# A change to a kernel

A Trainium2 kernel in raw Bass. Each change is traced through the code before it is run; then its result is given, and at the end why.

## The inputs

From the reference program:

~~~python
kernel_name = 'mk_decoder_postln_d1_seqx_r4_cc5b64'
~~~

The reference program's inputs, by name, type and shape:

~~~text
x: float32 [2, 1024, 256]
ctx_1024: float32 [2, 64, 256]
itok_BxSx64_0_2047: int32 [2, 1024, 64]
L0_attn_Wq: float32 [256, 128]
L0_attn_Wk: float32 [256, 128]
L0_attn_Wv: float32 [256, 256]
L0_attn_Wgk1: float32 [256, 16]
L0_attn_Wgk2: float32 [16, 128]
L0_attn_bgk2: float32 [128]
L0_attn_Wg: float32 [256, 256]
L0_attn_gnw: float32 [16]
L0_attn_Wo: float32 [256, 256]
L0_xattn_W_q: float32 [256, 256]
L0_xattn_W_kv_down: float32 [128, 256]
L0_xattn_W_kv_up: float32 [512, 128]
L0_xattn_W_out: float32 [256, 256]
L0_ffn_ln1_g: float32 [256]
L0_ffn_ln1_b: float32 [256]
L0_ffn_ln2_g: float32 [256]
L0_ffn_ln2_b: float32 [256]
L0_ffn_Wq: float32 [256, 256]
L0_ffn_bq: float32 [256]
L0_ffn_Wk: float32 [256, 256]
L0_ffn_bk: float32 [256]
L0_ffn_Wv: float32 [256, 256]
L0_ffn_bv: float32 [256]
L0_ffn_Wo: float32 [256, 256]
L0_ffn_bo: float32 [256]
L0_ffn_Wr: float32 [256, 8]
L0_ffn_br: float32 [8]
L0_ffn_e_w1: float32 [8, 256, 1024]
L0_ffn_e_b1: float32 [8, 1024]
L0_ffn_e_w2: float32 [8, 1024, 256]
L0_ffn_e_b2: float32 [8, 256]
~~~

## The kernel

This version passes the check below. Parts that the changes do not touch are left out, as marked.

~~~python
import itertools
from contextlib import ExitStack
import concourse.bass as bass
from concourse import mybir
F32 = mybir.dt.float32
F32R = mybir.dt.float32r
BF16 = mybir.dt.bfloat16
I32 = mybir.dt.int32
ALU = mybir.AluOpType
ACT = mybir.ActivationFunctionType
AX = mybir.AxisListType
P = 128
B = 2
T = 1024
N = B * T
D = 256
KD = D // P
H = 16
# ... lines 19 to 22 left out
BLK = 512
NB = N // BLK
TB = BLK // P
# ... lines 26 to 35 left out
    def __init__(self, sem, names, before=()):
        self.sem, self.names, self.before = sem, list(names), ["start", *before]
        assert len(set(self.names)) == len(self.names)
    def at(self, name, i=0):
        if name in self.before:
            return self.before.index(name) + 1
        return len(self.before) + i * len(self.names) + self.names.index(name) + 1
    def rounds(self, i):
        return len(self.before) + i * len(self.names)
class Kernel:
# ... lines 46 to 49 left out
    def sb(self, ctx, name, shape, dt=F32, side=None):
        return ctx.enter_context(self.nc.sbuf_tensor(name, shape, dt, side=side))
    def sem(self, name):
        return self.top.enter_context(self.nc.semaphore(name))
    def steps(self, name, names, before=()):
        return Steps(self.sem(name), names, before)
# ... lines 56 to 58 left out
            self.PS = self.top.enter_context(nc.psum_tensor("PS", [P, 8, BLK], F32))
            self.X = self.sb(self.top, "X", [P, NT, D])
            self.ident = self.sb(self.top, "ident", [P, P])
# ... lines 62 to 66 left out
            self.V = self.sb(r, "V", [P, NT, H, HD], side="right")
# ... lines 68 to 117 left out
        sb = lambda n, s, dt=F32: self.sb(c, n, s, dt)
        self.Wvp = sb("Wvp", [P, 2, KD, 2, P], F32R)
        self.headsum = sb("headsum", [P, 32])
        late = lambda h: self.V[:, h * (NT // 2):(h + 1) * (NT // 2), :, :].rearrange("p t h d -> p t (h d)")
        self.O, self.G = [sb("O", [P, NT // B, D]), late(0)], [sb("G", [P, NT // B, D]), late(1)]
        self.QT, self.KT, self.decay = sb("QT", [P, N]), sb("KT", [P, T]), sb("decay", [P, N])
        self.vT = sb("vT", [P, 2, T])
    def front(self, c):
        nc, a, PS, X, ident, G, R = self.nc, self.a, self.PS, self.X, self.ident, self.G, self.headsum
        XTp, Wvp, QT, KT, decay, O = self.XTp, self.Wvp, self.QT, self.KT, self.decay, self.O
        sb = lambda n, s, dt=F32: self.sb(c, n, s, dt)
        RQ, RS = 7, 6
        qh = sb("qh", [P, RQ, T])
        vparts, Wgp = self.vparts, self.Wgp
        OT = sb("OT", [P, T])
        hot = sb("c_hot", [P, RS, T], BF16)
# ... lines 134 to 146 left out
        upT = decay[:, 0:2 * D]
        downT, ctxT = (decay[:, 2 * D + x * KD * P:2 * D + (x + 1) * KD * P].rearrange("p (k n) -> p k n", k=KD) for x in range(2))
        ckv = self.L[:, 0, 0:2, :].rearrange("p t c -> p (t c)")
# ... lines 150 to 157 stand in the diff
        s_wl, s_wqk, s_gk, s_wv, s_wg, s_wo = (self.sem("g_" + n) for n in ("wl", "wqk", "gk", "wv", "wg", "wo"))
        C = self.steps("g_c", ["zero", "zeror", "eps", "ident", "r1", "r2"])
        S = self.steps("g_pe", ["T0", "T1", "low0a", "low0b", "z0", "k0", "q0", "idx", "G0", "T2", "G1", "T3", "k1", "low1", "z1", "q1", "G2", "G3",
                                "wqo", "udc", "ckv", "kv"])
        A = self.steps("g_act", ["wl", "x0", "x1", "wv", "low0a", "wqk", "low0b", "wg", "abs0", "exp0", "ln0", "decay0", "q0", "idx", "G0", "x2", "G1", "x3", "k1", "low1",
                                 "z1", "abs1", "exp1", "ln1", "k1b", "decay1", "q1", "G2", "G3", "wqo", "udc", "wo", "ckv", "khi"])
# ... lines 164 to 170 stand in the diff
        wide = lambda b0: PS[:, b0:b0 + 2, :].rearrange("p b n -> p (b n)")
# ... lines 172 to 178 stand in the diff
        def output(e, jj):
            e.wait_ge(s_h, jj + 1)
            if jj % HD == 0:
                e.wait_ge(A.sem, A.at(f"q{jj // HD}"))
            e.tensor_tensor(qh[:, jj % RQ, :], qh[:, jj % RQ, :], QT[:, batch(jj // HD)], ALU.mult).then_inc(s_qh, 1)
        with nc.Block() as block:
            @block.sync
            def _(e):
# ... lines 187 to 193 left out
                for jj in range(NJ):
# ... lines 195 to 198 left out
                    e.dma_start(self.vring[:, jj % VR, :], self.vT[j:P:DK, n % 2, :].unsqueeze(1).broadcast_to((H, DK, T))).then_inc(s_vb[jj % VR], 16)
            @block.gpsimd
            def _(e):
                e.sem_inc(C.sem, 1)
                e.memset(ident[:, :], 0.0).then_inc(C.sem, 1)
# ... lines 204 to 217 left out
                def indicator(n):
                    e.wait_ge(s_cnt, (n - RS) // 4 + 1)
                    e.tensor_scalar(hot[:, n % RS, :], self.idxT[:, :], float(context(n)), 0.5, ALU.is_ge, ALU.subtract).then_inc(s_hot, 1)
# ... lines 221 to 245 stand in the diff
                e.sem_inc(self.S1.sem, 1)
                e.sem_inc(self.c_cnt.sem, 1)
# ... lines 248 to 254 left out
                def low(i, b0):
                    for half in range(2):
                        e.wait_ge(V.sem, V.at("x3" if i else f"x{half}"))
                        last = project(Wlp, half, PS[0:LOW, b0 + half, :])
                        if half or not i:
                            last.then_inc(S.sem, 1)
                def gate(b0):
                    for half in range(2):
                        last = e.matmul(PS[:, b0 + half, :], Wgk2[:, :], lowT[:, half * BLK:(half + 1) * BLK], start=True, stop=True)
                    last.then_inc(S.sem, 1)
                def both(w, b0):
                    for half in range(2):
                        last = project(w, half, PS[:, b0 + half, :])
                    last.then_inc(S.sem, 1)
                def output_gates(k, b0):
# ... lines 270 to 275 left out
                    last.then_inc(S.sem, 1)
# ... lines 277 to 284 left out
                        last.then_inc(s_vt, 1)
                def sums(q):
# ... lines 287 to 300 stand in the diff
                        for r in range(KD):
                            last = e.transpose(PS[:, bank, (k * KD + r) * P:(k * KD + r + 1) * P], x[:, r, k * P:(k + 1) * P], ident[:, :])
                    return last
                def counts(u):
                    e.wait_ge(s_sg, len(of_scalar(0, min(4 * u + 4, NCTX + 1))))
                    if of_pool(4 * u + 4):
                        e.wait_ge(s_hot, len(of_pool(4 * u + 4)))
                    for b in range(2):
                        cols = slice(b * BLK, (b + 1) * BLK)
                        for k in range(4 if u < 16 else 0):
                            n = 4 * u + k
                            w = self.win2[:, 16 - u:48 - u] if n in pooled else self.win[:, 16 - u:48 - u] if u else self.win[:, 64:96]
                            last = e.matmul(PS[32 * k:32 * k + 32, 6 + b, :], w, hot[:, n % RS, cols], start=u == 0, stop=False, skip_group_check=True)
                        for k in range(1, 4) if u == 0 else (4,) if u == 16 else ():
                            last = e.matmul(PS[32 * k - 32:32 * k, 6 + b, :], self.win[:, 96:128], hot[:, (4 * u + k % 4) % RS, cols],
                                            start=False, stop=False, skip_group_check=True)
                    last.then_inc(s_cnt, 1)
                e.wait_ge(C.sem, C.at("ident"))
# ... lines 319 to 321 left out
                for k in range(2):
                    e.wait_ge(s_x[k], 16)
                    self.transposes(e, X, k, (2 * k, 2 * k + 1)).then_inc(S.sem, 1)
# ... lines 325 to 370 left out
                e.wait_ge(s_tok, 4)
# ... lines 372 to 379 left out
                e.wait_ge(s_tok, 6)
# ... lines 381 to 388 left out
                e.wait_ge(s_tok, 8)
# ... lines 390 to 395 left out
                e.wait_ge(s_tok, 10)
                output_gates(3, 4)
                counts(11)
                e.wait_ge(A.sem, A.at("G3"))
                e.wait_ge(self.s_cw, 16 * 5)
                weights_turned(self.wq, 4)
# ... lines 402 to 407 stand in the diff
                    for k in range(KD):
                        last = e.transpose(PS[:, 5, (KD * x + k) * P:(KD * x + k + 1) * P], src[:, 0, k * P:(k + 1) * P], ident[:, :])
                last.then_inc(S.sem, 1)
# ... lines 411 to 413 left out
                e.wait_ge(s_tok, 12)
                for kt in range(KD):
                    last = e.matmul(PS[:, 4, 0:P], downT[:, kt, :], ctxT[:, kt, :], start=kt == 0, stop=kt == KD - 1)
                last.then_inc(S.sem, 1)
# ... lines 418 to 438 stand in the diff
                    last = e.transpose(PS[:, 6 + t // 4, (t % 4) * P:(t % 4 + 1) * P], self.cntT[:, t * P:(t + 1) * P], ident[:, :])
                last.then_inc(self.c_cnt.sem, 1)
                turn(6)
# ... lines 442 to 459 stand in the diff
                e.sem_inc(self.V1.sem, 1)
                e.sem_inc(self.VC.sem, 1)
                e.sem_inc(self.VL.sem, 1)
# ... lines 463 to 466 left out
                def x_lo(k, b0):
                    e.wait_ge(A.sem, A.at(f"x{k}"))
                    e.tensor_tensor(XTp[1][:, :, block_cols(k)], PS[:, b0:b0 + 2, :], XTp[0][:, :, block_cols(k)].bitcast(F32), ALU.subtract).then_inc(V.sem, 1)
                def log_sigmoid(i):
                    e.wait_ge(A.sem, A.at(f"ln{i}"))
                    if i == 0:
                        e.wait_ge(V.sem, V.at("zmin0"))
                        e.tensor_tensor(z[:, :], z[:, :], decay[:, batch(0)], ALU.subtract).then_inc(V.sem, 1)
                        return
                    e.scalar_tensor_tensor(out=z[:, :], in0=z[:, :], scalar=0.0, in1=decay[:, batch(i)], op0=ALU.min, op1=ALU.subtract).then_inc(V.sem, 1)
                def product(jj):
# ... lines 478 to 480 left out
                    if jj == 0:
                        e.wait_ge(S.sem, S.at("k0"))
                    elif jj == HD:
                        e.wait_ge(A.sem, A.at("k1b"))
                    e.tensor_tensor(wide(0), self.vring[:, jj % VR, :], wide(2), ALU.mult).then_inc(s_kv, 1)
                def state(jj):
                    e.wait_ge(s_kv, jj + 1)
                    if jj % HD == 0:
                        e.wait_ge(A.sem, A.at(f"decay{jj // HD}"))
# ... lines 490 to 495 stand in the diff
                x_lo(1, 2)
                src = lambda g: Wv.rearrange("p k (h g j) -> p k g h j", g=2, j=DK)[:, :, g, :, :]
# ... lines 498 to 505 left out
                e.wait_ge(self.s_i, 16 * B)
# ... lines 507 to 514 left out
                e.tensor_copy(self.vT[:, 0, :], wide(vt_banks(0))).then_inc(s_hi, 1)
                e.wait_ge(A.sem, A.at("abs0"))
                e.tensor_scalar(z[:, :], wide(4), bgk2[:, 0:1], 0.0, ALU.add, ALU.min).then_inc(V.sem, 1)
                log_sigmoid(0)
                W, VC, VL = self.cWq, self.VC, self.VL
                product(0)
                for jj in range(NJ):
# ... lines 522 to 529 stand in the diff
                        x_lo(3, 6)
                    elif jj == 14:
# ... lines 532 to 550 stand in the diff
                        for b in range(B):
                            last = e.tensor_tensor(Vblk[:, b, :, :, :].rearrange("p a c d -> p a (c d)"),
                                                   PS[:, 4, b * D:(b + 1) * D].rearrange("p (a n) -> p a n", a=H // 2),
                                                   self.half[:, :, :].rearrange("p c d -> p (c d)").unsqueeze(1).broadcast_to((P, H // 2, 2 * HD)), ALU.mult)
# ... lines 555 to 565 stand in the diff
                self.c_x_parts(e, 0)
                e.wait_ge(self.AL.sem, self.AL.at("ln"))
                e.wait_ge(VL.sem, VL.at("none"))
                by = lambda x, b: x.rearrange("p t (k b r) -> p t k b r", k=4, b=B)[:, :, :, b, :]
                for b in range(B):
                    last = e.scalar_tensor_tensor(out=self.L[:, b, :, :].rearrange("p t (k r) -> p t k r", k=4), in0=by(none, b), scalar=-MASKED,
                                                  in1=by(lc, b), op0=ALU.mult, op1=ALU.add)
# ... lines 573 to 579 stand in the diff
                load(Wl, "Wgk1", s_wl)
                load(Wv, "Wv", s_wv)
                e.dma_start(Wgk2[:, :], a["L0_attn_Wgk2"]).then_inc(s_gk, 16)
# ... lines 583 to 588 left out
                e.sem_inc(self.AC.sem, 1)
                e.sem_inc(self.AL.sem, 1)
                for m in range(2):
                    e.sem_inc(self.OA[m].sem, 1)
                def x_hi(k, b0):
                    e.wait_ge(S.sem, S.at(f"T{k}"))
                    e.activation(XTp[0][:, :, block_cols(k)], PS[:, b0:b0 + 2, :], ACT.Copy).then_inc(A.sem, 1)
                def gate(i, b0):
                    e.wait_ge(S.sem, S.at(f"z{i}"))
                    if i == 0:
                        e.wait_ge(s_gk, 16 * 2)
                        e.activation(decay[:, batch(0)], wide(b0), ACT.Abs, bias=bgk2[:, 0:1]).then_inc(A.sem, 1)
                        return
                    e.wait_ge(A.sem, A.at("decay0"))
                    e.activation(z[:, :], wide(b0), ACT.Identity, bias=bgk2[:, 0:1]).then_inc(A.sem, 1)
                    e.wait_ge(A.sem, A.at(f"z{i}"))
                    e.activation(decay[:, batch(i)], z[:, :], ACT.Abs).then_inc(A.sem, 1)
                def gate_exp(i):
                    e.wait_ge(A.sem, A.at(f"abs{i}"))
                    e.activation(decay[:, batch(i)], decay[:, batch(i)], ACT.Exp, scale=-1.0).then_inc(A.sem, 1)
                def gate_ln(i):
                    e.wait_ge(A.sem, A.at(f"exp{i}"))
                    e.activation(decay[:, batch(i)], decay[:, batch(i)], ACT.Ln, bias=1.0).then_inc(A.sem, 1)
                def gate_decay(i):
                    e.wait_ge(V.sem, V.at(f"u{i}"))
                    e.activation(decay[:, batch(i)], z[:, :], ACT.Exp, scale=1.0 / 16.0).then_inc(A.sem, 1)
                def queries(i, b0):
                    e.wait_ge(S.sem, S.at(f"q{i}"))
                    e.activation(QT[:, batch(i)], wide(b0), ACT.Copy, scale=DK ** -0.5).then_inc(A.sem, 1)
                def silu(k, b0):
                    e.wait_ge(S.sem, S.at(f"G{k}"))
                    e.activation(self.out_tiles(G, k), self.pair_banks(b0), ACT.Silu).then_inc(A.sem, 1)
                def values_copy(n):
# ... lines 622 to 624 left out
                    e.activation(self.vT[:, n % 2, :], wide(vt_banks(n)), ACT.Copy).then_inc(s_hi, 1)
                def sums_out(q, half):
                    cols = slice(half * BLK, (half + 1) * BLK)
# ... lines 628 to 638 stand in the diff
                            e.wait_ge(s_cnt, (n - RS) // 4 + 1)
                        c = context(n) if n < NCTX else NCTX
                        e.activation(hot[:, n % RS, :], self.idxT[:, :], ACT.Sign, bias=self.cid[:, c:c + 1], scale=2.0).then_inc(s_sg, 1)
                def low_copy(half):
                    cols = slice(half * BLK, (half + 1) * BLK)
                    e.wait_ge(S.sem, S.at(f"low0{'ab'[half]}"))
                    e.activation(lowT[:, cols], PS[0:LOW, 4 + half, :], ACT.Copy).then_inc(A.sem, 1)
# ... lines 646 to 666 left out
                e.wait_ge(S.sem, S.at("idx"))
                e.activation(self.idxT[:, :], wide(4), ACT.Copy).then_inc(A.sem, 1)
# ... lines 669 to 689 left out
                e.wait_ge(S.sem, S.at("low1"))
# ... lines 691 to 711 left out
                e.activation(wide(2), KT[:, :], ACT.Copy).then_inc(A.sem, 1)
# ... lines 713 to 720 left out
                tokens(3, 0)
                signs(38, 39)
                tokens(3, 1)
# ... lines 724 to 729 stand in the diff
                sums_out(4, 0)
                signs(45, 46)
                sums_out(4, 1)
                tokens(4, 0)
# ... lines 734 to 745 stand in the diff
                e.activation(upT, PS[:, 4, :], ACT.Copy)
                e.activation(decay[:, 2 * D:4 * D], PS[:, 5, :], ACT.Copy).then_inc(A.sem, 1)
                e.wait_ge(s_wo, 16 * (1 + P // HD))
                e.activation(self.Wo[:, :, :], self.Wo[:, :, :], ACT.Copy, scale=gnw[:, 0:1]).then_inc(A.sem, 1)
                signs(51, 53)
                sums_out(5, 0)
                signs(53, 54)
                sums_out(5, 1)
                tokens(5, 0)
                signs(54, 55)
                tokens(5, 1)
                signs(55, 56)
                e.wait_ge(S.sem, S.at("ckv"))
                e.activation(ckv, PS[:, 4, 0:P], ACT.Copy)
                e.activation(ckv2, PS[:, 4, 0:P].rearrange("p (b c) -> p b c", b=B).unsqueeze(2).broadcast_to((P, B, 2, NCTX)),
# ... lines 761 to 794 stand in the diff
        self.XTp = [sb(f"XTp{n}", [P, KD, T], F32R) for n in range(2)]
        with ExitStack() as ring:
            self.vring = self.sb(ring, "vring", [P, 4, T])
        self.vparts = sb("vparts", [P, 2, 2, T], F32R)
        self.Wgp = [sb(f"Wgp{p}", [P, KD, D], F32R) for p in range(2)]
        self.identr_c = sb("c_idr", [P, P], F32R)
# ... lines 801 to 804 left out
        self.OA = [self.steps(f"go_act{m}", ["sq", "sqrt", "ogT", *(["sd", "out"] if m >= 2 else ["y", "sd"])]) for m in range(NB)]
        self.OV = [self.steps(f"go_dve{m}", ["ms", "rs", *(["norm", "gate"] if m >= 2 else []), *self.NORM, "nmr", "out"]) for m in range(NB)]
        self.og, self.ogT = {}, {}
# ... lines 808 to 811 left out
    def out_square(self, e, m):
        e.activation(self.og[m], self.out_tiles(self.O, m), ACT.Square, scale=HD ** -0.5).then_inc(self.OA[m].sem, 1)
    def out_means(self, e, m):
        e.wait_ge(self.OA[m].sem, self.OA[m].at("sq"))
        e.tensor_reduce(self.o_ms[m % 2][:, :], self.by_head(self.og[m]), AX.X, ALU.add).then_inc(self.OV[m].sem, 1)
    def out_root(self, e, m):
        e.wait_ge(self.OV[m].sem, self.OV[m].at("ms"))
        e.activation(self.o_rs[m % 2][:, :], self.o_ms[m % 2][:, :], ACT.Sqrt, bias=self.eps[:, 0:1]).then_inc(self.OA[m].sem, 1)
    def out_gated(self, e, m):
        rs, V, og = self.o_rs[m % 2], self.OV[m], self.og[m]
        e.wait_ge(self.OA[m].sem, self.OA[m].at("sqrt"))
        e.reciprocal(rs[:, :], rs[:, :]).then_inc(V.sem, 1)
        e.wait_ge(V.sem, V.at("rs"))
        e.tensor_tensor(self.by_head(og), self.by_head(self.out_tiles(self.O, m)), rs[:, :].unsqueeze(2).broadcast_to((P, TB * H, HD)), ALU.mult).then_inc(V.sem, 1)
        e.wait_ge(V.sem, V.at("norm"))
        e.tensor_tensor(og, og, self.out_tiles(self.G, m), ALU.mult).then_inc(V.sem, 1)
    def out_reciprocal(self, e, m):
        e.wait_ge(self.OA[m].sem, self.OA[m].at("sqrt"))
# ... lines 830 to 842 left out
    def out_copy(self, e, m, banks):
        e.wait_ge(self.OS[m].sem, self.OS[m].at("turn"))
        e.activation(self.ogT[m], self.PS[:, banks[0]:banks[1] + 1, :], ACT.Copy).then_inc(self.OA[m].sem, 1)
    def out_product(self, e, m, banks, ts):
        e.wait_ge(self.OA[m].sem, self.OA[m].at("ogT"))
        for t in ts:
            y = self.PS[:, banks[t // 2], t % 2 * D:(t % 2 + 1) * D]
            for kt in range(KD):
                e.matmul(y, self.ogT[m][:, kt, t * P:(t + 1) * P], self.Wo[:, kt, :], start=kt == 0, stop=False)
            last = e.matmul(y, self.ident[:, :], self.X[:, m * TB + t, :], start=False, stop=True)
        if t == TB - 1:
            last.then_inc(self.OS[m].sem, 1)
    def out_stats(self, e, m, banks):
        e.wait_ge(self.OS[m].sem, self.OS[m].at("wo"))
        self.norm_stats(e, self.OV[m], 0, lambda t: self.PS[:, banks[t // 2], t % 2 * D:(t % 2 + 1) * D], self.o_st[m % 2], self.o_mv[m % 2])
    def out_stored(self, e, m, banks):
        e.wait_ge(self.OS[m].sem, self.OS[m].at("wo"))
        e.activation(self.X[:, m * TB:(m + 1) * TB, :], self.pair_banks(banks[0]), ACT.Copy).then_inc(self.OA[m].sem, 1)
    def out_stats_stored(self, e, m):
        e.wait_ge(self.OA[m].sem, self.OA[m].at("y"))
        self.norm_stats(e, self.OV[m], 0, lambda t: self.X[:, m * TB + t, :], self.o_st[m % 2], self.o_mv[m % 2])
    def out_rows_pool(self, e, m, done):
        e.wait_ge(self.OV[m].sem, self.OV[m].at("nmr"))
        for t in range(TB):
            x = self.X[:, m * TB + t, :]
            last = e.tensor_scalar(x, x, self.o_rstd[m % 2][:, t:t + 1], self.o_nmr[m % 2][:, t:t + 1], ALU.mult, ALU.add)
        last.then_inc(done, 1)
    def out_deviation(self, e, m):
        self.norm_sd(e, self.OA[m], self.OV[m], 0, self.o_mv[m % 2], self.o_sd[m % 2])
    def out_rstd(self, e, m):
        self.norm_rstd(e, self.OV[m], self.OA[m], 0, self.o_sd[m % 2], self.o_rstd[m % 2])
        e.scalar_tensor_tensor(out=self.o_nmr[m % 2][:, :], in0=self.o_mv[m % 2][:, :, 0], scalar=-1.0, in1=self.o_rstd[m % 2][:, :],
                               op0=ALU.mult, op1=ALU.mult).then_inc(self.OV[m].sem, 1)
    def out_rows(self, e, m, banks):
# ... lines 877 to 880 left out
        last.then_inc(self.OA[m].sem, 1)
    def out_rows_vector(self, e, m, banks):
        e.wait_ge(self.OV[m].sem, self.OV[m].at("nmr"))
        for t in range(TB):
            last = e.tensor_scalar(self.X[:, m * TB + t, :], self.PS[:, banks[t // 2], t % 2 * D:(t % 2 + 1) * D],
                                   self.o_mv[m % 2][:, t, 0:1], self.o_rstd[m % 2][:, t:t + 1], ALU.subtract, ALU.mult)
# ... lines 887 to 893 stand in the diff
        self.selaug = sb("c_selaug", [P, H // 2, 2, NCTX], F32R)
        self.L = sb("c_L", [P, B, T // P, NCTX])
# ... lines 896 to 902 left out
        self.cntT = self.L[:, :, :, :].rearrange("p b t k -> p (b t k)")
        self.s_i, self.s_cw = self.sem("c_i"), self.sem("c_w")
        self.C = self.steps("cs_pool", ["z1", "z2", "z3", "z4", "z5", "cid", "m16a", "half_a", "win", "sa1", "m16b", "half_b"] + [f"sb{n}" for n in range(4)])
# ... lines 906 to 909 left out
    def cross_constants(self, e):
        a, C, s_w, m16, half, win, selaug, cid = self.a, self.C, self.s_cw, self.m16, self.half, self.win, self.selaug, self.cid
# ... lines 912 to 935 left out
        sel(selaug[:, :, :, :], ALU.not_equal, 1.0, 0, [[0, H // 2], [0, 2], [-1, NCTX]], 1).then_inc(C.sem, 1)
# ... lines 937 to 944 left out
            sel(selaug[:, pairs, :, :], ALU.not_equal, 1.0, -NCTX - HG * r - 4 * g, [[-2, 2], [-1, 2], [0, NCTX]], 1).then_inc(C.sem, 1)
    def cross_steps(self):
# ... lines 947 to 953 stand in the diff
        self.A2 = self.steps("cb_act2", [f"p{k}" for k in range(H // 2)])
        self.A3 = self.steps("cb_act3", ["sd"])
        self.V1 = self.steps("cb_dve1", ["xT0", "xTlo0", "xTlo1", "q0", "qlo0", "qlo1", "L"] + [f"m{t}" for t in range(TB)] + ["augTlo"])
# ... lines 957 to 960 left out
        self.xT, self.qT0, self.cWq = part(0), part(1), self.Wgp
# ... lines 962 to 970 left out
    def c_x_parts(self, e, m):
# ... lines 972 to 974 left out
        for kt in range(KD):
            if kt:
                e.wait_ge(self.A1.sem, self.A1.at("xT1", m))
            e.tensor_tensor(self.xT[1][:, kt, :], self.PS[:, kt, :], self.xT[0][:, kt, :].bitcast(F32), ALU.subtract).then_inc(self.V1.sem, 1)
# ... lines 979 to 987 left out
    def c_q1(self, e, m, hi, b0):
        e.wait_ge(self.S1.sem, self.S1.at("q", m))
        e.activation(hi[:, 1, :], self.PS[:, b0 + 1, :], ACT.Copy, scale=HD ** -0.5).then_inc(self.A1.sem, 1)
    def c_q_parts(self, e, m, hi, lo, b0):
# ... lines 992 to 994 left out
        for g in range(KD):
            if g:
                e.wait_ge(self.A1.sem, self.A1.at("q1", m))
            e.scalar_tensor_tensor(out=lo[:, g, :], in0=self.PS[:, b0 + g, :], scalar=HD ** -0.5,
                                   in1=hi[:, g, :].bitcast(F32), op0=ALU.mult, op1=ALU.subtract).then_inc(self.V1.sem, 1)
    def cross_blocks(self, c):
        nc, PS, X, L, ident = self.nc, self.PS, self.X, self.L, self.ident
        sb = lambda n, s, dt=F32: self.sb(c, n, s, dt)
# ... lines 1003 to 1018 left out
        G2, G3 = (4, 5), (6, 7)
        s_cnt, VL, AL, VC, AC = self.c_cnt, self.VL, self.AL, self.VC, self.AC
# ... lines 1021 to 1024 left out
        with nc.Block() as block:
            @block.gpsimd
            def _(e):
                e.memset(aug[:, :, NCTX + H:P], 0.0).then_inc(s_z, 1)
                e.memset(halfc[:, :, :, :, :], 0.0).then_inc(s_z, 1)
# ... lines 1030 to 1035 stand in the diff
            def _(e):
                e.wait_ge(self.OV[3].sem, self.OV[3].at("gate"))
                self.f_load(e)
# ... lines 1039 to 1050 left out
            def _(e):
                e.sem_inc(S2.sem, 1)
                e.sem_inc(S3.sem, 1)
                e.sem_inc(self.FS.sem, 1)
# ... lines 1055 to 1060 stand in the diff
                    e.wait_ge(V1.sem, V1.at(f"m{t - 2}" if t >= 2 else "qlo1", m))
                    e.wait_ge(A1.sem, A1.at("q1", m))
                    if m and t == 1:
# ... lines 1064 to 1071 left out
                    if m == 0 and t == 0:
                        e.wait_ge(AC.sem, AC.at("L"))
# ... lines 1074 to 1082 left out
                def exps(m, g):
                    b, _ = where(m)
# ... lines 1085 to 1091 left out
                    for n, (u, v) in enumerate(PASSES):
                        for j in range(4):
                            R = slice(32 * j, 32 * j + 32)
# ... lines 1095 to 1101 left out
                def values(m, g):
                    b, _ = where(m)
# ... lines 1104 to 1169 left out
                e.wait_ge(self.FV.sem, self.FV.at("klo", 0))
# ... lines 1171 to 1177 left out
            def _(e):
# ... lines 1179 to 1195 left out
                for m in range(2, NB):
                    e.sem_inc(self.OA[m].sem, 1)
                self.out_square(e, 2)
# ... lines 1199 to 1204 stand in the diff
                self.out_copy(e, 3, G3)
                augThi(0)
# ... lines 1207 to 1247 left out
            def _(e):
# ... lines 1249 to 1255 left out
                def mask(m):
                    b, tile0 = where(m)
                    e.tensor_copy(aug[:, :, 0:NCTX], L[:, b, tile0:tile0 + TB, :]).then_inc(V1.sem, 1)
# ... lines 1259 to 1265 left out
                def augTlo(m):
                    e.wait_ge(A1.sem, A1.at("augThi", m))
                    e.tensor_tensor(augT[m % 2][1][:, :], PS[:, 2, :], augT[m % 2][0][:, :].bitcast(F32), ALU.subtract).then_inc(V1.sem, 1)
# ... lines 1269 to 1277 left out
                def residual(m):
                    e.wait_ge(S3.sem, S3.at("wo", m))
# ... lines 1280 to 1290 left out
                mask(0)
                self.out_means(e, 2)
# ... lines 1293 to 1298 stand in the diff
                maximum(0, 3)
                self.out_stats(e, 2, G2)
                augTlo(0)
# ... lines 1302 to 1307 stand in the diff
                    q_parts(m + 1)
                    if m == 2:
# ... lines 1310 to 1350 left out
        sb = lambda n, s, dt=F32: self.sb(c, n, s, dt, side="right")
# ... lines 1352 to 1454 left out
    def f_store(self, e, m):
        dst = self.parts.rearrange("q (b g p) t -> q b p g t", b=B, g=KD)
        b, cols = m // 2, slice(m % 2 * BLK, (m % 2 + 1) * BLK)
        for n, (S, name) in enumerate(((self.FA, "qhi"), (self.FV, "qlo"), (self.FA, "khi"), (self.FV, "klo"))):
            e.wait_ge(S.sem, S.at(name, m))
            e.dma_start(dst[n, b, :, :, cols], self.f_part[n][:, :, :].bitcast(F32)).then_inc(self.s_st, 16)
    def load_part(self, e, dst, slots, n, h, sem, tiles=(0, TB)):
        cols = slice(h * BLK + tiles[0] * P, h * BLK + tiles[1] * P)
# ... lines 1463 to 1497 left out
    def attend(self, c):
        sb = lambda n, s, dt=F32: self.sb(c, n, s, dt)
        self.Q.append(sb("aQ1", [P, 2, T], F32R))
        self.K.append(sb("aK1", [P, 2, T], F32R))
        nc, PS, V_, OT, Q, K = self.nc, self.PS, self.V, self.OT, self.Q, self.K
# ... lines 1503 to 1515 left out
        NU, AHEAD = len(UNITS), 2
# ... lines 1517 to 1544 left out
        A = self.steps("a_p", [f"p{b}" for b in range(NB_)])
        AO = self.steps("a_o", ["low", "high"])
        AR = self.steps("a_ar", ["low", "high"])
        VC = self.steps("a_max", [f"c{u}" for u in range(NU)])
# ... lines 1549 to 1551 left out
        C = self.steps("a_pool", ["s0", "t1", "s1", "s2", "zlow", "vs", "s7", "t8", "s8", "zhigh", "s9"])
        s_two, s_q, s_k = self.s_two, self.s_q, self.s_kk
        n_half = 16 * 6
        FREE, SPARE, LAST_BANKS = (2, 3), 0, (4, 5, 6, 1)
        bank_of = lambda g, b: LAST_BANKS[b % 4] if g + 1 == NG else 4 + b % 3
# ... lines 1557 to 1561 left out
        with nc.Block() as block:
            @block.gpsimd
            def _(e):
# ... lines 1565 to 1629 left out
            def _(e):
# ... lines 1631 to 1653 left out
            def _(e):
# ... lines 1655 to 1692 left out
                def unit_diagonal(m, u, g, slot):
# ... lines 1694 to 1697 left out
                    def scores(r2, c0, s, t, w):
                        R = rows_of(r2)
                        e.matmul(bank[r2][:, c0:c0 + w], Q[q][R, s, tile(t)], K[q][R, s, k0:k0 + w], start=c0 == 0, stop=False)
                    def mask(r2, part, cols):
                        R = rows_of(r2)
# ... lines 1703 to 1705 left out
                    if kind == "q3":
                        for r2 in (0, 1):
                            scores(r2, 0, s, TB * h + 3, 4 * P)
                        cols = [x[:, 3:4, :] for x in quarters]
                    elif kind == "q2":
# ... lines 1711 to 1714 left out
                        cols = [x[:, 2:4, :] for x in quarters]
                    else:
# ... lines 1717 to 1719 left out
                        cols = [x[:, 1:4:2, :] for x in quarters]
# ... lines 1721 to 1800 left out
                e.wait_ge(self.FV.sem, self.FV.at("klo", 2))
# ... lines 1802 to 1815 left out
                e.wait_ge(self.FV.sem, self.FV.at("klo", NB - 1))
# ... lines 1817 to 1899 left out
            def _(e):
# ... lines 1901 to 1907 left out
                        e.wait_ge(ST.sem, ST.at("T", m))
                    e.activation(*rows(m, 0, h), ACT.Copy).then_inc(AR.sem, 1)
                def sums_out(m, h):
                    e.wait_ge(SP.sem, SP.at(f"pv{(2, NQD - 1)[h]}", m))
                    e.activation(OT[:, m, h * BLK:(h + 1) * BLK], PS[:, 7, :], ACT.Copy).then_inc(AO.sem, 1)
# ... lines 1913 to 1968 left out
            def _(e):
# ... lines 1970 to 1999 left out
                        e.wait_ge(ST.sem, ST.at("T", m))
# ... lines 2001 to 2043 left out
        sb = lambda n, s, dt=F32: self.sb(c, n, s, dt)
# ... lines 2045 to 2059 left out
        sb = lambda n, s, dt=F32: self.sb(c, n, s, dt)
# ... lines 2061 to 2067 left out
        a, (Wo, bo, g2, b2, Wr, br, eb, eb2, s_w, _) = self.a, self.route_weights
# ... lines 2069 to 2085 left out
        half = w.shape[1] // 2
# ... lines 2087 to 2182 left out
        e.wait_ge(self.SR.sem, self.SR.at("wo", m))
# ... lines 2184 to 2235 left out
    def moe(self, c):
        nc, a, PS, X, w_all = self.nc, self.a, self.PS, self.X, self.w_all
        sb = lambda n, s, dt=F32: self.sb(c, n, s, dt)
# ... lines 2239 to 2256 left out
        STREAM = [(n, k) for k in range(NB) for n in range(EARLY)] + [(n, k) for n in range(EARLY, E) for k in range(NB)]
# ... lines 2258 to 2268 left out
        A = self.steps("x_act", [f"g{f}" for f in range(NF)], ["b1"])
        V = self.steps("x_dve", [n for f in range(NF) for n in (f"hi{f}", f"lo{f}")])
# ... lines 2271 to 2277 left out
        AL = self.steps("x_lnact", ["sd"])
        VL = self.steps("x_ln", ["stats", "mv", "rstd", "out"])
        s_wd, s_wb, s_out = self.sem("x_wd"), self.sem("x_wb"), self.sem("x_store")
        with nc.Block() as block:
            @block.sync
            def _(e):
# ... lines 2284 to 2300 left out
            def _(e):
# ... lines 2302 to 2311 left out
            def _(e):
# ... lines 2313 to 2346 left out
                def last_rows(f, ts):
                    it = NI - 1
                    n, _ = STREAM[it]
# ... lines 2350 to 2397 left out
            def _(e):
# ... lines 2399 to 2462 left out
            def _(e):
# ... lines 2464 to 2492 left out
                    e.wait_ge(SF.sem, SF.at("T", i))
# ... lines 2494 to 2627 left out
~~~

## The check

Each version is built for the chip and then run in the instruction-level simulator with its race detector on. The run must end, and the outputs must be finite and agree with the reference within bounds. A version can fail by a data race, a semaphore race, a deadlock, NaN or inf, wrong values, a read of memory that it has not written, or a refusal by the build. The simulator fills memory that was never written with NaN and refuses most reads of bytes that still belong to an earlier tile. The race detector takes semaphore waits and drains, with what follows from them, as order. Queue order serves between TensorE's matmuls and transposes, except in the row-tile case below; on another engine it does not order a compute instruction's write after an earlier compute instruction's read, whatever the distance. It also counts as data races, when nothing orders them, two engines on one PSUM bank and 32-partition quadrant, reads included; two matmuls from different row tiles of one tiling mode into one bank and quadrant; and two Pool instructions in which different Q7 cores both read or both write the same 16 partitions, the cores being counted from each operand's start partition. A wait on an engine's compute instruction covers its earlier compute instructions. Most reads of SBUF or PSUM bytes last written under another tensor's name are refused, padding included.

## Change 1, to the kernel above

~~~diff
--- before.py
+++ after.py
@@ -150,8 +150,8 @@
         ckv2 = self.L[:, 1, 0:4, :].rearrange("p (b a) c -> p b a c", b=B)
         kT = [decay[:, (2 + x) * D:(3 + x) * D] for x in range(2)]
         keys_of = lambda x, b, g: kT[x][:, g * P + b * NCTX:g * P + (b + 1) * NCTX]
-        WqT, WoutT, Vblk = self.WqT, self.WoutT, self.Vblk
-        lc, none = (x.rearrange("p (t n) -> p t n", n=P) for x in (z[:, :], decay[:, 0:T]))
+        WoutT, Vblk = self.WoutT, self.Vblk
+        lc, none = (x.rearrange("p (t n) -> p t n", n=P) for x in (z[:, :], hot[:, 0:4, :].rearrange("p r t -> p (r t)").bitcast(F32)[:, 0:T]))
         SB = (4, 5)
         NJ, NQ, TBt = B * HD, B * 4, T // P
         s_x = [self.sem(f"g_x{k}") for k in range(NB)]
@@ -164,7 +164,8 @@
         V = self.steps("g_dve", ["wl", "x0", "x1", "wv", "wqk", "neg", "wrap", "clamp", "wg", "zmin0", "u0", "x2", "x3", "u1", "klo", "keys"])
         s_vt, s_hi, s_kv, s_h, s_qh, s_s, s_o, s_t, s_tok, s_sg, s_cnt = (
             self.sem("gs_" + n) for n in ("vt", "hi", "kv", "h", "qh", "s", "o", "t", "tok", "sg", "cnt"))
-        s_fin, s_hot, s_row, s_gate = self.sem("gs_fin"), self.sem("gs_hot"), self.sem("gs_row"), self.sem("gs_gate")
+        s_fin, s_hot, s_gate = self.sem("gs_fin"), self.sem("gs_hot"), self.sem("gs_gate")
+        self.s_row = self.sem("gs_row")
         VR = 4
         s_vb = [self.sem(f"gs_vb{n}") for n in range(VR)]
         context = lambda n: 16 * (n % 4) + n // 4
@@ -172,7 +173,8 @@
         batch = lambda i: slice(i * T, (i + 1) * T)
         block_cols = lambda k: slice(k % 2 * BLK, (k % 2 + 1) * BLK)
         vt_banks = lambda n: 4 if n else 0
-        pooled = (11, 19, 27, 35, 43, 51, 59)
+        bank_of = lambda q: 6 if q == NQ - 1 else 4
+        pooled = (11, 19, 27, 35)
         of_scalar = lambda first, last: [n for n in range(first, last) if n not in pooled]
         of_pool = lambda last: [n for n in pooled if n < last]
         PASSES = ((0, 0), (1, 0), (0, 1))
@@ -221,25 +223,23 @@
                 def keys_lo(b, g):
                     e.tensor_tensor(self.cK[1][:, b, g, :, :], keys_of(1, b, g).unsqueeze(1).broadcast_to((P, HG, NCTX)),
                                     self.m16[:, :].unsqueeze(2).broadcast_to((P, HG, NCTX)), ALU.mult).then_inc(self.s_kblk, 1)
-                for jj in range(NJ - 1):
+                for jj in range(NJ):
                     output(e, jj)
-                    if jj in (4, 7, 10, 15, 19, 22, 25):
+                    if jj in (4, 7, 10, 15):
                         if jj == 4:
                             e.wait_ge(A.sem, A.at("idx"))
-                        indicator(pooled[(4, 7, 10, 15, 19, 22, 25).index(jj)])
+                        indicator(pooled[(4, 7, 10, 15).index(jj)])
                     elif jj == 23:
                         self.out_gated_pool(e, 0, s_gate)
                     elif jj == 24:
                         self.out_gated_pool(e, 1, s_gate)
-                    elif jj == 26:
-                        e.wait_ge(V.sem, V.at("klo"))
-                        e.wait_ge(S.sem, S.at("G3"))
-                        for b in range(B):
-                            for g in range(KD):
-                                keys_lo(b, g)
-                    elif jj == 29:
-                        self.out_rows_pool(e, 0, s_row)
-                self.out_rows_pool(e, 1, s_row)
+                    elif jj == 30:
+                        self.out_rows_pool(e, 0, self.s_row)
+                e.wait_ge(V.sem, V.at("klo"))
+                e.wait_ge(S.sem, S.at("G3"))
+                for b in range(B):
+                    for g in range(KD):
+                        keys_lo(b, g)
             @block.tensor
             def _(e):
                 e.sem_inc(S.sem, 1)
@@ -287,14 +287,14 @@
                     e.wait_ge(s_qh, 4 * q + 4)
                     for half in range(2):
                         for r in range(4):
-                            last = e.matmul(PS[32 * r:32 * r + 32, 4 + half, :], self.headsum[:, :],
+                            last = e.matmul(PS[32 * r:32 * r + 32, bank_of(q) + half, :], self.headsum[:, :],
                                             qh[:, (4 * q + r) % RQ, half * BLK:(half + 1) * BLK], start=True, stop=True)
                         last.then_inc(s_s, 1)
                 def turn(q):
                     for half in range(2):
                         e.wait_ge(s_o, 2 * q + half + 1)
                         for t in range(TB * half, TB * half + TB):
-                            last = e.transpose(PS[:, 4 + half, t % TB * P:(t % TB + 1) * P], OT[:, t * P:(t + 1) * P], self.ident[:, :])
+                            last = e.transpose(PS[:, bank_of(q) + half, t % TB * P:(t % TB + 1) * P], OT[:, t * P:(t + 1) * P], self.ident[:, :])
                         last.then_inc(s_t, 1)
                 def weights_turned(x, bank):
                     for k in range(KD):
@@ -402,6 +402,7 @@
                 weights_turned(self.wout, 5).then_inc(S.sem, 1)
                 counts(12)
                 e.wait_ge(A.sem, A.at("wqo"))
+                e.wait_ge(self.VC.sem, self.VC.at("Wlo"))
                 for r in range(4):
                     e.transpose(PS[:, 4, r * P:(r + 1) * P], self.up[:, r, :], ident[:, :])
                 for x, src in enumerate((self.down, self.ctx)):
@@ -418,21 +419,21 @@
                 counts(13)
                 e.wait_ge(A.sem, A.at("ckv"))
                 self.out_turn_pooled(e, 0, SB, s_gate)
-                e.wait_ge(self.OA[0].sem, self.OA[0].at("ogT"))
+                counts(14)
+                e.wait_ge(A.sem, A.at("wo"))
+                self.out_product(e, 0, SB, (0, 1))
+                counts(15)
+                self.out_product(e, 0, SB, (2, 3))
+                counts(16)
+                e.wait_ge(self.OA[0].sem, self.OA[0].at("y"))
                 for g in range(KD):
                     e.matmul(PS[:, 5, g * P:(g + 1) * P], upT[:, g * P:(g + 1) * P], ckv, start=True, stop=True)
                 for b in range(B):
                     last = e.matmul(PS[:, 4, b * D:(b + 1) * D], ckv2[:, b, :, :].rearrange("p a c -> p (a c)"), upT[:, D:2 * D],
                                     start=True, stop=True)
                 last.then_inc(S.sem, 1)
-                counts(14)
                 e.wait_ge(A.sem, A.at("khi"))
                 e.wait_ge(V.sem, V.at("keys"))
-                self.out_product(e, 0, SB, (0, 1))
-                counts(15)
-                self.out_product(e, 0, SB, (2, 3))
-                counts(16)
-                e.wait_ge(self.OA[0].sem, self.OA[0].at("y"))
                 sums(6)
                 e.wait_ge(s_fin, 1)
                 for t in range(T // P):
@@ -442,18 +443,16 @@
                 e.wait_ge(s_tok, 14)
                 self.out_turn_pooled(e, 1, SB, s_gate)
                 self.out_product(e, 1, SB, (0, 1))
-                e.wait_ge(s_row, 1)
+                self.out_product(e, 1, SB, (2, 3))
+                e.wait_ge(self.s_row, 1)
                 e.wait_ge(s_h, NJ)
                 self.c_turn(e, 0)
-                self.out_product(e, 1, SB, (2, 3))
-                e.wait_ge(self.OA[1].sem, self.OA[1].at("y"))
+                e.wait_ge(self.VL.sem, self.VL.at("none"))
                 sums(7)
-                e.wait_ge(self.VC.sem, self.VC.at("ident"))
                 self.c_q(e, 0, 2)
                 turn(7)
-                e.wait_ge(self.VL.sem, self.VL.at("none"))
-                for _ in range(14):
-                    e.matmul(PS[:, 6, :].rearrange("p (c n) -> p c n", n=P), self.identr_c[:, :], self.identr_c[:, :].unsqueeze(1).broadcast_to((P, TB, P)), start=True, stop=True)
+                for _ in range(5):
+                    e.matmul(PS[:, 0, :].rearrange("p (c n) -> p c n", n=P), self.identr_c[:, :], self.identr_c[:, :].unsqueeze(1).broadcast_to((P, TB, P)), start=True, stop=True)
             @block.vector
             def _(e):
                 e.sem_inc(V.sem, 1)
@@ -490,6 +489,8 @@
                     if jj >= RQ:
                         e.wait_ge(s_s, 2 * ((jj - RQ) // 4) + 2)
                     e.tensor_tensor_scan(qh[:, jj % RQ, :], decay[:, batch(jj // HD)], wide(0), 0.0, ALU.mult, ALU.add).then_inc(s_h, 1)
+                e.wait_ge(C.sem, C.at("ident"))
+                e.tensor_copy(self.identr_c[:, :], ident[:, :]).then_inc(self.VC.sem, 1)
                 e.wait_ge(A.sem, A.at("wl"))
                 weights_lo(Wl, Wlp).then_inc(V.sem, 1)
                 x_lo(0, 0)
@@ -522,8 +523,6 @@
                     state(jj)
                     if jj + 1 < NJ:
                         product(jj + 1)
-                    else:
-                        output(e, jj)
                     if jj == 2:
                         x_lo(2, 6)
                     elif jj == 3:
@@ -532,19 +531,18 @@
                         log_sigmoid(1)
                     elif jj == 19:
                         self.out_means(e, 0)
-                    elif jj == 22:
+                    elif jj == 21:
                         self.out_means(e, 1)
-                    elif jj == 23:
+                    elif jj == 24:
                         self.out_reciprocal(e, 0)
-                    elif jj == 24:
+                    elif jj == 25:
                         self.out_reciprocal(e, 1)
-                    elif jj == 25:
+                    elif jj == 26:
                         e.wait_ge(A.sem, A.at("wqo"))
-                        e.tensor_copy(W[0][:, :, :], WqT[:, :, :]).then_inc(VC.sem, 1)
-                        e.wait_ge(VC.sem, VC.at("Whi"))
-                        e.tensor_tensor(W[1][:, :, :], WqT[:, :, :], W[0][:, :, :].bitcast(F32), ALU.subtract).then_inc(VC.sem, 1)
-                        e.tensor_copy(self.identr_c[:, :], ident[:, :]).then_inc(VC.sem, 1)
-                    elif jj == 27:
+                        flat_w = lambda x: x.rearrange("p k n -> p (k n)")
+                        e.tensor_tensor(flat_w(W[1][:, :, :]), PS[:, 4, :], flat_w(W[0][:, :, :]).bitcast(F32), ALU.subtract).then_inc(VC.sem, 1)
+                    elif jj == 30:
+                        self.out_rstd(e, 0)
                         e.wait_ge(A.sem, A.at("khi"))
                         e.tensor_tensor(kT[1].bitcast(F32R), PS[:, 5, 0:2 * P], kT[0], ALU.subtract).then_inc(V.sem, 1)
                         e.wait_ge(self.C.sem, self.C.at("half_b"))
@@ -555,11 +553,7 @@
                         last.then_inc(V.sem, 1)
                     elif jj == 29:
                         self.out_stats_stored(e, 0)
-                    elif jj == 30:
-                        self.out_rstd(e, 0)
                 e.wait_ge(self.c_cnt.sem, self.c_cnt.at("turn"))
-                e.wait_ge(self.s_kblk, B * KD)
-                e.wait_ge(self.AC.sem, self.AC.at("Khi"))
                 cnt = PS[:, 6:8, :].rearrange("p b (t n) -> p (b t) n", n=P)
                 e.tensor_scalar(lc, cnt, 1.0, None, ALU.max).then_inc(VL.sem, 1)
                 e.tensor_scalar(none, cnt, 1.0, 1.0, ALU.min, ALU.subtract).then_inc(VL.sem, 1)
@@ -573,7 +567,6 @@
                 last.then_inc(VL.sem, 1)
                 self.out_stats_stored(e, 1)
                 self.c_q_parts(e, 0, *self.qT0, 2)
-                self.out_rstd(e, 1)
             @block.scalar
             def _(e):
                 load = lambda t, w, sem: e.dma_start(t, a["L0_attn_" + w].rearrange("(k p) n -> p k n", p=P)).then_inc(sem, 16)
@@ -628,11 +621,11 @@
                     e.wait_ge(s_s, 2 * q + half + 1)
                     if q:
                         e.wait_ge(s_t, 2 * q + half - 1)
-                    e.activation(OT[:, cols], PS[:, 4 + half, :], ACT.Copy).then_inc(s_o, 1)
+                    e.activation(OT[:, cols], PS[:, bank_of(q) + half, :], ACT.Copy).then_inc(s_o, 1)
                 def tokens(q, half):
                     e.wait_ge(s_t, 2 * q + half + 1)
                     e.activation(O[q // 4][:, TB * half:TB * half + TB, :].rearrange("p t (h j) -> p t j h", j=HD)[:, :, q % 4 * 4:q % 4 * 4 + 4, :],
-                                 PS[:, 4 + half, :].rearrange("p (t j h) -> p t j h", t=TB, j=4)[:, :, :, 0:H], ACT.Copy).then_inc(s_tok, 1)
+                                 PS[:, bank_of(q) + half, :].rearrange("p (t j h) -> p t j h", t=TB, j=4)[:, :, :, 0:H], ACT.Copy).then_inc(s_tok, 1)
                 def signs(first, last):
                     for n in of_scalar(first, last):
                         if n >= RS:
@@ -724,6 +717,7 @@
                 signs(39, 40)
                 e.wait_ge(s_tok, 8)
                 self.out_square(e, 0)
+                self.out_square(e, 1)
                 signs(40, 42)
                 silu(2, 4)
                 signs(42, 45)
@@ -734,12 +728,11 @@
                 signs(46, 47)
                 tokens(4, 1)
                 signs(47, 50)
-                self.out_square(e, 1)
                 silu(3, 4)
                 signs(50, 51)
                 self.out_root(e, 0)
                 e.wait_ge(S.sem, S.at("wqo"))
-                e.activation(WqT[:, :, :].rearrange("p k n -> p (k n)"), PS[:, 4, :], ACT.Copy)
+                e.activation(self.cWq[0][:, :, :].rearrange("p k n -> p (k n)"), PS[:, 4, :], ACT.Copy)
                 e.activation(WoutT[:, :, :].rearrange("p k n -> p (k n)"), PS[:, 5, :], ACT.Copy).then_inc(A.sem, 1)
                 self.out_root(e, 1)
                 e.wait_ge(S.sem, S.at("udc"))
@@ -761,34 +754,32 @@
                              ACT.Copy).then_inc(A.sem, 1)
                 signs(56, 58)
                 self.out_copy(e, 0, SB)
-                signs(58, 61)
+                signs(58, 65)
+                self.out_stored(e, 0, SB)
                 e.wait_ge(S.sem, S.at("kv"))
                 e.activation(kT[0].bitcast(F32R), PS[:, 5, 0:2 * P], ACT.Copy).then_inc(A.sem, 1)
-                signs(61, 65)
+                e.wait_ge(s_cnt, 17)
+                e.activation(self.cntT[:, :], wide(6), ACT.Copy).then_inc(s_fin, 1)
+                self.out_deviation(e, 0)
+                sums_out(6, 0)
+                sums_out(6, 1)
+                tokens(6, 0)
+                tokens(6, 1)
+                self.out_copy(e, 1, SB)
                 e.wait_ge(A.sem, A.at("khi"))
                 e.wait_ge(self.C.sem, self.C.at("m16b"))
                 for h in range(HG):
                     last = e.activation(self.cK[0][:, :, :, h, :], kT[0].rearrange("p (g b c) -> p b g c", g=KD, b=B), ACT.Copy, scale=self.m16[:, h:h + 1])
                 last.then_inc(self.AC.sem, 1)
-                self.out_stored(e, 0, SB)
-                e.wait_ge(s_cnt, 17)
-                e.activation(self.cntT[:, :], wide(6), ACT.Copy).then_inc(s_fin, 1)
-                sums_out(6, 0)
-                sums_out(6, 1)
-                tokens(6, 0)
-                tokens(6, 1)
-                self.out_deviation(e, 0)
-                self.out_copy(e, 1, SB)
                 e.wait_ge(self.VL.sem, self.VL.at("least"))
                 e.activation(lc, lc, ACT.Ln).then_inc(self.AL.sem, 1)
                 self.c_x1(e, 0)
                 self.out_stored(e, 1, SB)
                 sums_out(7, 0)
                 sums_out(7, 1)
-                self.c_q1(e, 0, self.qT0[0], 2)
                 tokens(7, 0)
                 tokens(7, 1)
-                self.out_deviation(e, 1)
+                self.c_q1(e, 0, self.qT0[0], 2)
     def out_buffers(self, c):
         sb = lambda n, s, dt=F32: self.sb(c, n, s, dt)
         self.Wo = sb("Wo", [P, KD, D])
@@ -887,7 +878,7 @@
         last.then_inc(self.OV[m].sem, 1)
     def cross_buffers(self, c, c2):
         sb = lambda n, s, dt=F32: self.sb(c, n, s, dt)
-        self.WqT, self.WoutT = sb("c_WqT", [P, KD, D]), sb("c_WoutT", [P, KD, D])
+        self.WoutT = sb("c_WoutT", [P, KD, D])
         self.Kblk = sb("c_Kblk", [P, B, KD, HG, NCTX])
         self.Vblk = sb("c_Vblk", [P, B, H // 2, 2, HD])
         self.half = sb("c_half", [P, 2, HD])
@@ -947,7 +938,7 @@
         self.c_cnt = self.steps("cc_pe2", ["turn"])
         self.s_kblk = self.sem("cb_klo")
         self.VL, self.AL = self.steps("cc_dve2", ["least", "none", "L"]), self.steps("cc_act2", ["ln"])
-        self.VC, self.AC = self.steps("cb_const", ["Whi", "Wlo", "ident"]), self.steps("cb_const2", ["Khi", "L"])
+        self.VC, self.AC = self.steps("cb_const", ["ident", "Wlo"]), self.steps("cb_const2", ["Khi", "L"])
         self.S1 = self.steps("cb_pe1", ["turn", "q"] + [f"s{t}" for t in range(TB)] + ["aug"])
         self.S2, self.S3 = self.steps("cb_pe2", [f"e{k}" for k in range(H // 2)]), self.steps("cb_pe3", ["pv0", "pv1", "wo"])
         self.A1 = self.steps("cb_act1", ["xT1", "q1", "augThi"])
@@ -1030,6 +1021,7 @@
                 e.wait_ge(s_z, 2)
                 for c in range(TB):
                     e.tensor_copy(halfc[:, c, c, :, :], self.half[:, :, 0:4]).then_inc(s_z, 1)
+                self.out_rows_pool(e, 1, self.s_row)
                 self.attend_constants(e, self.s_k)
                 self.attend_rows(e, 0, self.s_k, 4)
             @block.sync
@@ -1055,6 +1047,8 @@
                 def turn(m):
                     if m:
                         e.wait_ge(V1.sem, V1.at("m2", m - 1))
+                    if m == 1:
+                        e.wait_ge(self.s_row, 2)
                     self.c_turn(e, m)
                 def scores(m, t):
                     b, tile0 = where(m)
@@ -1199,6 +1193,7 @@
                 e.wait_ge(VL.sem, VL.at("L"))
                 e.activation(Lr[:, :, :, :], L[:, :, :, :], ACT.Copy).then_inc(AC.sem, 1)
                 self.out_root(e, 2)
+                self.out_deviation(e, 1)
                 self.out_square(e, 3)
                 self.out_copy(e, 2, G3)
                 self.out_root(e, 3)
@@ -1293,6 +1288,7 @@
                 maximum(0, 0)
                 maximum(0, 1)
                 self.out_gated(e, 2)
+                self.out_rstd(e, 1)
                 self.out_means(e, 3)
                 self.out_gated(e, 3)
                 maximum(0, 2)
@@ -1302,6 +1298,7 @@
                 self.out_rstd(e, 2)
                 x_parts(1)
                 self.out_stats(e, 3, G3)
+                e.wait_ge(self.s_row, 2)
                 self.out_rstd(e, 3)
                 self.out_rows_vector(e, 3, G3)
                 for m in range(NB - 1):
~~~

### Trace

1. The diff, hunk by hunk.
- Names: `WqT` is dropped; `none` moves from `decay[:, 0:T]` to an fp32 view of `hot`.
- `s_row` becomes `self.s_row`. `bank_of(q)` is added (6 for q = 7). `pooled` shrinks from seven entries to (11, 19, 27, 35).
- Pool: all NJ outputs move here, with four indicators; rows(0) is at jj 30 and `keys_lo` comes last; rows(1) leaves.
- PE: `sums` and `turn` use `bank_of`; a wait on `VC` "Wlo" precedes the udc transposes; `counts(14..16)` and `out_product(0)` come before the kv matmuls; the tail is reordered with 5 dummy matmuls on bank 0.
- Vector: `identr_c` is copied early; means, reciprocal, Wlo, rstd and keys shift; `W[1]` is taken from PSUM bank 4; the waits on `s_kblk` and `Khi` go.
- Scalar: `out_square(1)` is earlier; the wqo copy goes into `cWq[0]`; `signs(58, 65)` is merged; `out_deviation(1)` leaves.
- Buffers and steps: `c_WqT` goes; `VC` becomes "ident", "Wlo".
- Cross block: Pool rows(1), PE wait on `s_row` 2, Scalar deviation(1), Vector rstd(1), and a wait before rstd(3).

2. `none` in `hot`. The slice `[:, 0:T]` of the fp32 view takes 4096 bytes per partition, which is slots 0 and 1 of 1024 bf16 each. Could a `counts` matmul still read them? Vector first waits on `c_cnt` "turn", which PE raises after `counts(16)`, so every such read is covered. The writers of `hot` (Scalar `s_sg`, Pool `s_hot`) were waited for by `counts`. The tensor name is the same, so no stale-name read arises. With `none` out of `decay`, the dropped `s_kblk` and `Khi` waits no longer guard `kT` at columns 512 to 1023. Closed.

3. `cWq[0]` is `Wgp[0]`. Is the gate product still reading it when Scalar writes? Scalar waits S "wqo", which PE raises after `output_gates(3, 4)`; closed. Vector then reads `PS[:, 4, :]` after A "wqo", and PE's next write to bank 4 waits on `VC.at("Wlo")`. "start" is 1, "ident" 2, "Wlo" 3, and Vector issues the increments in that order. A Vector instruction may take one tensor input from PSUM by the Trainium skill's PSUM page; this one takes one, with the other in SBUF. Closed.

4. Does the new PE wait on "Wlo" form a cycle through Vector? Vector does it at jj 26, after `state(26)`, which needs `s_s` at least 2*((26-7)//4)+2 = 10. That is the ten increments of sums(0..4), and the `s_tok` 10 wait that precedes this code on PE already implies them. At jj 25, `out_reciprocal(1)` needs `out_root(1)`, which sits on Scalar after the wqo copies and before the udc wait. No cycle by this path alone.

5. `pooled` and the sign counts. `counts(u)` waits `s_sg` for `len(of_scalar(0, min(4 * u + 4, NCTX + 1)))`, so contexts 43, 51 and 59 now have to come from Scalar. Does each `signs` call come early enough?
- n = 43 lies in `signs(42, 45)`. Its slot wait is (43-6)//4+1 = 10, the same as for 42 and 44, so the call asks nothing new. `counts(10)` already needed 42 from that call.
- n = 59 lies in `signs(58, 65)`. Its slot wait is 53//4+1 = 14, met by `counts(13)`. `counts(14)` needs up to 59, and Scalar reaches that after `out_copy(0)`, whose turn PE issues before `counts(14)`. Closed.
- n = 51 lies in `signs(51, 53)`. This one needs both queues laid out.

6. Scalar's queue near 51: `signs(47, 50)`, `silu(3, 4)`, `signs(50, 51)` (which does only n = 50), `out_root(e, 0)`, wait S "wqo", two copies, `out_root(e, 1)`, `e.wait_ge(S.sem, S.at("udc"))`, the `upT` and `decay` copies, the wait on `s_wo`, the `Wo` scaling, then `signs(51, 53)`.
PE's queue: `counts(11)`, wait "G3", `weights_turned(self.wq, 4)`, `weights_turned(self.wout, 5).then_inc(S.sem, 1)` (wqo), `counts(12)`, wait A "wqo", wait "Wlo", the transposes of `up`, `down` and `ctx`, and only then `last.then_inc(S.sem, 1)`, which is "udc", the step after "wqo" in S.

7. The values: `counts(12)` has 4u+4 = 52, and `of_scalar(0, 52)` is 52 numbers less 11, 19, 27, 35, so it waits for `s_sg` 48. Scalar through n = 50 has made 51-4 = 47 increments. Under the old list, 43 and 51 were pooled as well, so the wait was 46 and Scalar had made 46 by then. Hence the old order ran.
Now the 48th increment is n = 51. It stands behind the wait for "udc", and "udc" stands behind `counts(12)`. PE waits for Scalar and Scalar for PE.

8. Could anything else raise `s_sg`? The printed increment is in `signs` alone; Pool's `indicator` raises `s_hot`. The earlier `signs` calls are partly left out, but each context has one call, and the printed ones run on contiguously (38,39; 39,40; 40,42; 42,45; 45,46; 46,47; 47,50; 50,51; 51,53), so n = 51 is not issued before. Pool indicators stop at the fourth, 35. The cycle does not depend on timing.

9. The remaining places. `bank_of(7)` = 6: `sums(7)` now waits on `VL` "none", Vector's last read of banks 6 and 7. rows(1): Pool raises `s_row` to 2; PE `turn(1)` waits for it, and Vector waits for it before `out_rstd(3)` overwrites `o_rstd[1]`. Vector's own reads of `o_mv[1]` in `out_rstd(1)` precede `out_gated(3)`'s waits on OV[3], which come before `out_stats(3)` rewrites it. `turn(1)` waits on "m2" of m = 0, which Vector raises after `out_rstd(1)`, so no cycle arises there. `out_square(1)` after `s_tok` 8 has all of O for batch 0; where `og[1]` lies is left out. None of these comes before the stop in step 7.

10. Forecast: Scalar and PE stop against each other, Scalar at S "udc" and PE at `counts(12)` with `s_sg` at 47 of 48, on every schedule. No earlier certain fault was found. The version should end in a deadlock.

Verdict before the run: it deadlocks (chance of passing: 3 in 100).

### Result

The version deadlocked.

~~~text
DeadlockException: Deadlock detected!
simulate(): machine quiescent with 20 timeline(s) still parked — deadlock:
  core 0 I-1288: parked on SemWait { wait: SyncWait { sync_type: semaphore, id: 151, ant_name: Some("gs_s"), wait_mode: sem_ge_imm, wait_value: Some(12), wait_reg: None }, receive_overhead_ns: 7 }
  core 0 I-1597: parked on SemWait { wait: SyncWait { sync_type: semaphore, id: 143, ant_name: Some("g_pe"), wait_mode: sem_ge_imm, wait_value: Some(21), wait_reg: None }, receive_overhead_ns: 8 }
  core 0 I-1704: parked on SemWait { wait: SyncWait { sync_type: semaphore, id: 97, ant_name: Some("barrier_Pool_Activation_PE_DVE_SP_release"), wait_mode: sem_ge_imm, wait_value: Some(1), wait_reg: None }, receive_overhead_ns: 0 }
  core 0 I-298: parked on SemWait { wait: SyncWait { sync_type: semaphore, id: 149, ant_name: Some("gs_h"), wait_mode: sem_ge_imm, wait_value: Some(28), wait_reg: None }, receive_overhead_ns: 35 }
[cut]
~~~

## Trying a fix

Step 7 of the trace found it: `g_pe` 21 is Scalar's wait for "udc", `gs_s` 12 Vector's `state(27)`, `gs_h` 28 Pool's `output(27)`. The cut print shows no `counts(12)` wait. Context 51 must be signed before "udc"; beside 50 it keeps the same slot wait, 12.

~~~diff
--- before.py
+++ after.py
@@ -730,5 +730,5 @@
                 signs(47, 50)
                 silu(3, 4)
-                signs(50, 51)
+                signs(50, 52)
                 self.out_root(e, 0)
                 e.wait_ge(S.sem, S.at("wqo"))
@@ -741,5 +741,5 @@
                 e.wait_ge(s_wo, 16 * (1 + P // HD))
                 e.activation(self.Wo[:, :, :], self.Wo[:, :, :], ACT.Copy, scale=gnw[:, 0:1]).then_inc(A.sem, 1)
-                signs(51, 53)
+                signs(52, 53)
                 sums_out(5, 0)
                 signs(53, 54)
~~~

`signs(50, 52)` brings `s_sg` to 48, so `counts(12)` can run and "udc" follows. Both contexts need only `counts(11)`, which PE issues before its "G3" wait. The later counts, 52 for `counts(13)` and 61 for `counts(16)`, recount without a cycle. No space is added. The remaining risk is a race that the stop hid. Chance of passing: 72 in 100.

The patched version passed the check.

The run confirms that the cycle is gone and that no second fault lay behind it in the simulator; the patched version was not run on a chip. The patch cures the fault: n = 51 only moves up in Scalar's queue, and the shorter `pooled` stays whole. A call `signs(51, 52)` just before Scalar's "udc" wait would serve too, since "wqo" precedes `counts(12)`. The clean run bears out the earlier `out_square(e, 1)`; the place of `og[1]` remains unseen.

## Why change 1 failed

The rule comes from the code's own waits against in-order queues: an increment that a wait counts must not stand behind a step which the waiting engine issues only after that wait. Before the change Pool made context 51, at jj 22, outside Scalar's queue, so Scalar's wait for "udc" could not hold it back. A chip would hang too (not run).

The trace in hindsight. The forecast was right. Step 7 decided it, with steps 6 and 8 supplying the order and the sole increment. One sentence is false: step 9 ends by saying that none of its places comes before the stop, but Scalar issues `out_square(1)` before `signs(40, 42)`, well ahead of its "udc" wait. That did no harm, as the patched version keeps the line. The result confirms step 4: Vector, parked in `state(27)`, had passed "Wlo" at jj 26, so that wait was not the block. Step 8 rested partly on left-out `signs` calls, step 9 on the left-out place of `og[1]` and on the left-out `maximum` for "m2"; the patched version keeps those lines and ran clean in the simulator. No second fault was named.

To carry over. When work items move from one engine's list to another's, recount each cumulative wait on the receiving semaphore and check that the last increment it needs is queued ahead of any wait on what the waiting engine issues afterwards.
